# A change to a kernel

A Trainium2 kernel in raw Bass. Each change is traced through the code before it is run; then its result is given, and at the end why.

## The inputs

From the reference program:

~~~python
kernel_name = 'mk_cond_seq_d4_seqx_r4_a5e1bf'
~~~

The reference program's inputs, by name, type and shape:

~~~text
x: float32 [8, 512, 256]
cond_256: float32 [8, 64]
L0_cond_norm_w: float32 [256, 64]
L0_cond_up_w: float32 [2048, 256]
L0_cond_down_w: float32 [256, 1024]
L1_cond_Wd: float32 [128, 256]
L1_cond_bd: float32 [128]
L1_cond_Wu: float32 [256, 128]
L1_cond_bu: float32 [256]
L1_cond_Wdd: float32 [32768, 64]
L1_cond_bdd: float32 [32768]
L1_cond_Wdu: float32 [32768, 64]
L1_cond_bdu: float32 [32768]
L2_cond_attn_gamma_w: float32 [256, 64]
L2_cond_attn_beta_w: float32 [256, 64]
L2_cond_W_q: float32 [256, 256]
L2_cond_W_k: float32 [256, 256]
L2_cond_W_v: float32 [256, 256]
L2_cond_W_o: float32 [256, 256]
L2_cond_attn_alpha_w: float32 [256, 64]
L2_cond_ffn_gamma_w: float32 [256, 64]
L2_cond_ffn_beta_w: float32 [256, 64]
L2_cond_gate_w: float32 [1024, 256]
L2_cond_hidden_w: float32 [1024, 256]
L2_cond_out_w: float32 [256, 1024]
L2_cond_out_b: float32 [256]
L2_cond_ffn_alpha_w: float32 [256, 64]
L3_cond_weight: float32 [256]
L3_cond_bias: float32 [256]
L3_cond_lin_w: float32 [256, 64]
L3_cond_lin_b: float32 [256]
~~~

## The kernel

This version passes the check below. Parts that the changes do not touch are left out, as marked.

~~~python
from contextlib import ExitStack
import concourse.bass as bass
from concourse import mybir
F32 = mybir.dt.float32
F32R = mybir.dt.float32r
BF16 = mybir.dt.bfloat16
ACT = mybir.ActivationFunctionType
ALU = mybir.AluOpType
AX = mybir.AxisListType.X
P = 128
NB, L, D = 8, 512, 256
KD = D // P
C = 64
FF = 1024
KF = FF // P
BN = 128
NH, DH = 16, 16
GH = 4
NG = NH // GH
KT = L // P
NT = NB * KT
SLOTS = 6
QROWS = SLOTS * DH
SROWS = QROWS + 3
# ... lines 25 to 35 left out
def build(nc, x, xT, condT, cond_w, vec, up_wT, down_wT, gen_w, gen_base, gen_bias,
          wqT, wkT, wvT, woT, gate_wT, hid_wT, out_wT, outT):
    ctx = ExitStack()
    with ctx:
        names = [0]
        def sb(c, name, shape, dt=F32):
            names[0] += 1
            return c.enter_context(nc.sbuf_tensor(f"{name}_{names[0]}", shape, dt))
# ... lines 44 to 58 left out
        qo_dram = nc.dram_tensor("q_parts", [NB, QROWS, NH, L], BF16, kind="Internal").ap()
        ko_dram = nc.dram_tensor("k_parts", [NB, QROWS, NH, L], BF16, kind="Internal").ap()
        den_dram = nc.dram_tensor("denominators", [NB, NH, L], F32, kind="Internal").ap()
        rcp_dram = nc.dram_tensor("reciprocals", [NB, NH, L], F32, kind="Internal").ap()
# ... lines 63 to 68 left out
def quantised_block(nc, ctx, sb, pb, sem, x, xT, condT, cond_w, vec, up_wT, down_wT,
                    gen_w, gen_base, gen_bias, xres, gen, cv, vecs, c3, w2, afob, mean_w, eps6, eps5):
    with ctx:
        xtok = sb(ctx, "xtok", [P, NB, KT, D])
# ... lines 73 to 113 left out
        S = {n: sem(ctx, "a_" + n) for n in (
            "up_loaded down_loaded small_loaded cond_zeroed cond_loaded xT0_loaded xT1_loaded x0_loaded xT_loaded x_loaded "
            "chunk0_loaded chunk1_loaded base_loaded consts ident up_hi up_split down_abs wsum wq_chain down_q "
            "cond_ps cv cvx c3 sq_chain ssq r0sq r0 xs_f xs_hi xs gate_done gelu val_done h qchain q "
            "qT_ps qT down x1 x1T_ps x1T gen_ps gen basev").split()}
# ... lines 119 to 160 left out
        def _(act):
# ... lines 162 to 179 left out
            def squares(n0, n1):
                for n in range(n0, n1):
                    if n:
                        act.wait_ge(S["sq_chain"], n)
                    nc.scalar.activation(sq[:], xtok[:, n // KT, n % KT], ACT.Square,
# ... lines 185 to 191 left out
            squares(0, KT)
            roots(0, KT)
            def evac_qT(n):
                act.wait_ge(S["qT_ps"], n + 1)
                if not (isinstance(n, int) and n == 0):
# ... lines 197 to 203 left out
            for i, first, last in batches(act):
                for c in range(2):
                    for t in range(KT):
# ... lines 207 to 210 left out
                        if not first or u >= 3:
                            evac_x1T(n - 3, (2 * i + (u - 3) // KT) if u >= 3 else 2 * i - 1, (t - 3) % KT)
# ... lines 213 to 221 left out
                        if first and u == 2:
                            act.wait_ge(S["x_loaded"], 16 * (NB - 1))
                            squares(KT, 4 * KT)
                        if first and u == 3:
                            squares(4 * KT, NT)
                            roots(KT, NT)
# ... lines 228 to 233 left out
        def _(dve):
            def scaled_x(b):
                if isinstance(b, int):
# ... lines 237 to 240 left out
                if not (isinstance(b, int) and b == 0):
                    dve.wait_ge(S["xs_hi"], b)
                    dve.wait_ge(S["xs"], b)
                for k in range(KD):
                    ins = nc.vector.tensor_scalar(
                        xs_f[:, k], xres[:, bass.ds(b, 1), k].rearrange("p a t -> p (a t)"),
                        cv[:, C_NORM, k, bass.ds(b, 1)], None, ALU.mult)
                ins.then_inc(S["xs_f"], 1)
            def low_x(b, par):
                dve.wait_ge(S["xs_hi"], b + 1)
                if not (isinstance(b, int) and b < 2):
                    dve.wait_ge(S["val_done"], 4 * (b - 1))
                nc.vector.tensor_tensor(xs_lo[par][:], xs_f[:], xs_hi[par][:].bitcast(F32),
                                        ALU.subtract).then_inc(S["xs"], 1)
# ... lines 255 to 259 left out
            for k in range(KD):
# ... lines 261 to 263 left out
                ins = nc.vector.tensor_tensor(up_lo[:, k], up_raw[:, k], up_hi[:, k].bitcast(F32), ALU.subtract)
            ins.then_inc(S["up_split"], 1)
# ... lines 266 to 269 left out
            nc.vector.reciprocal(r0[:, 0:KT], rms[:, 0:KT]).then_inc(S["r0"], 1)
# ... lines 271 to 280 left out
            nc.vector.tensor_scalar(down_raw, down_raw, MAGIC, -1.0, ALU.subtract, ALU.max) \
# ... lines 282 to 299 left out
            def residual(n, b, t):
                dve.wait_ge(S["down"], n + 1)
                if not (isinstance(n, int) and n == 0):
# ... lines 303 to 307 left out
            for i, first, last in batches(dve):
                for c in range(2):
                    for t in range(KT):
                        u = 4 * c + t
                        n = 8 * i + u
                        if not first or u >= 2:
                            m = u - 2
                            residual(n - 2, (2 * i + m // KT) if m >= 0 else 2 * i - 1, m % KT)
# ... lines 316 to 337 left out
                        nc.vector.tensor_scalar(q[:], rnd[:], MAGIC, 127.0, ALU.subtract, ALU.min) \
# ... lines 339 to 341 left out
                        if first and u == 3:
                            dve.wait_ge(S["r0sq"], 2)
                            nc.vector.reciprocal(r0[:, KT:NT], rms[:, KT:NT]).then_inc(S["r0"], 1)
# ... lines 345 to 347 left out
                        if t == KT - 1:
# ... lines 349 to 358 left out
        def _(pe):
            pe.wait_ge(S["small_loaded"], 32)
            pe.wait_ge(S["cond_loaded"], 32)
            for m in range(8):
                for k in range(KD):
                    o = (m * KD + k) * NB
                    ins = nc.tensor.matmul(gen_ps[:, o:o + NB], condw[:, m, k * P:(k + 1) * P],
                                           cond_diag[0:C, 0, :], start=True, stop=True)
            ins.then_inc(S["cond_ps"], 1)
# ... lines 368 to 373 left out
            def up(ps, col, par, t):
                for half in range(2):
                    o = col + half * 512
                    steps = [(k, a, w) for k in range(KD)
                             for a, w in hi_lo_passes((xs_hi[par], xs_lo[par]), (up_hi, up_lo))]
                    for s, (k, a, w) in enumerate(steps):
                        ins = nc.tensor.matmul(ps[:, half * 512:(half + 1) * 512],
                                               a[:, k, t * P:(t + 1) * P], w[:, k, o:o + 512],
                                               start=s == 0, stop=s == len(steps) - 1)
                return ins
            def down(n):
                pe.wait_ge(S["qT"], n + 1)
                if not (isinstance(n, int) and n == 0):
                    pe.wait_ge(S["x1"], n)
                for k in range(KF):
                    ins = nc.tensor.matmul(y_ps[:, 0:D], qT[:, k], dq[:, k], start=k == 0, stop=k == KF - 1)
                ins.then_inc(S["down"], 1)
            def transpose_q(n):
                pe.wait_ge(S["q"], n + 1)
                if not (isinstance(n, int) and n == 0):
                    pe.wait_ge(S["qT"], n)
                for k in range(KF):
                    ins = nc.tensor.transpose(qT_ps[:, k], q[:, k * P:(k + 1) * P], ident_b[:])
                ins.then_inc(S["qT_ps"], 1)
            def transpose_x1(n):
                pe.wait_ge(S["x1"], n + 1)
                if not (isinstance(n, int) and n == 0):
                    pe.wait_ge(S["x1T"], n)
                for k in range(KD):
                    ins = nc.tensor.transpose(x1T_ps[:, k, 0:P], x1[:, k * P:(k + 1) * P], ident[:])
                ins.then_inc(S["x1T_ps"], 1)
            for i, first, last in batches(pe):
                for c in range(2):
                    for t in range(KT):
# ... lines 408 to 429 left out
                            else:
                                pe.wait_ge(S["gen"], 2 * i + c)
                        for m in range(8 * t, 8 * t + 8):
                            ins = nc.tensor.matmul(gen_ps[:, m * 16:(m + 1) * 16], chunk[c][:, m],
                                                   cond_diag[:].rearrange("p a b -> p (a b)"),
                                                   start=True, stop=True)
                        if t == KT - 1:
                            ins.then_inc(S["gen_ps"], 1)
            transpose_q(NT - 1)
            down(NT - 2)
            transpose_x1(NT - 2)
            down(NT - 1)
            transpose_x1(NT - 1)
def attention(nc, ctx, sb, pb, sem, wqT, wkT, wvT, woT, xres, gen, cv, vecs, mean_w, eps6,
              qo_dram, ko_dram, den_dram, rcp_dram):
    with ctx:
        w_hi = {n: sb(ctx, f"w{n}_hi", [P, KD, D], F32R) for n in "qko"}
        w_lo = {n: sb(ctx, f"w{n}_lo", [P, KD, D], F32R) for n in "qko"}
        wv = sb(ctx, "wv", [P, KD, D])
        g_hi = sb(ctx, "g_hi", [P, 512], F32R)
        g_lo = sb(ctx, "g_lo", [P, 512], F32R)
        hf = sb(ctx, "hf", [P, KD, L])
        m_hi = sb(ctx, "m_hi", [P, KD, L], F32R)
        m_lo = sb(ctx, "m_lo", [P, KD, L], F32R)
        rn = sb(ctx, "rn", [P, L])
# ... lines 455 to 466 stand in the diff
        mx = sb(ctx, "mx", [P, KT, GH])
        mr = sb(ctx, "mr", [P, KT, GH])
        mparts = sb(ctx, "mparts", [P, KT, 3, GH], BF16)
        mT = sb(ctx, "mT", [3 * GH, L], BF16)
        ident_b = sb(ctx, "identb", [P, P], BF16)
        st_ps = [pb(ctx, f"st_ps{i}", [P, 2, L]) for i in range(2)]
        mx_ps = [pb(ctx, f"mx_ps{i}", [P, L]) for i in range(2)]
# ... lines 474 to 482 stand in the diff
        ring = [sem(ctx, f"b_ring{g}_loaded") for g in range(NG)]
        mrow = [sem(ctx, f"b_mrow{g}_loaded") for g in range(NG)]
        block = ctx.enter_context(nc.Block())
        def iterations(eng):
            def flags(j):
                return (j, 0 <= j + 1 < NB, 0 <= j < NB, 0 <= j - 1 < NB, 0 <= j - 2 < NB)
            for j in (-1, 0, 1):
                yield flags(j)
            with eng.Fori(2, NB - 1) as j:
                yield (j, True, True, True, True)
            for j in (NB - 1, NB, NB + 1):
                yield flags(j)
        def wait(eng, name, count):
            if not (isinstance(count, int) and count <= 0):
                eng.wait_ge(S[name], count)
        def wait_apart(eng, name, count, held):
            if isinstance(count, int):
                return wait(eng, name, count)
            value = eng.to_reg(count)
            eng.wait_ge(*held)
            eng.wait_ge(S[name], value)
        def one(ap, i):
            return ap[:, bass.ds(i, 1)]
        def x_of(b, k):
            return one(xres, b)[:, :, k].rearrange("p a t -> p (a t)")
        def x_all(b):
            return one(xres, b).rearrange("p a k t -> p (a k) t")
        def head_of(j, i):
            return (j - 1, i + LEAD) if i + LEAD < NH else (j, i + LEAD - NH)
        def has_max(i, has_p, has_b):
            return has_b if i + LEAD < NH else has_p
        def split_group(i):
            h = (i + LEAD) % NH
            return h // GH if h % GH == GH - 1 else None
        @block.sync
        def _(sp):
            raw = pbuf[0][:].rearrange("p a k t -> p (a k t)")
            for n, w in enumerate((wqT, wkT, woT)):
                sp.dma_start(raw[:, n * 512:(n + 1) * 512].rearrange("p (k n) -> p k n", k=KD),
                             w.rearrange("(k p) n -> p k n", p=P)).then_inc(S["wload"], 16)
            sp.dma_start(wv[:], wvT.rearrange("(k p) n -> p k n", p=P)).then_inc(S["wvload"], 16)
# ... lines 524 to 530 stand in the diff
            def store_max(b, g):
                wait(sp, "mT", NG * b + g + 1)
                for part in range(3):
                    sp.dma_start(qring[QROWS + part:QROWS + part + 1, g], mT[part * GH:(part + 1) * GH, :]) \
                        .then_inc(mrow[g], 16)
            def store_parts(p, m):
                wait(sp, "qk_mid", 4 * p + m + 1)
                wait(sp, "qk_lo", 4 * p + m + 1)
# ... lines 539 to 546 stand in the diff
                    wait(sp, "on_lo", b)
                for a in range(GH):
                    h = GH * g + a
                    sp.dma_start(opk[(h % 8) * DH:(h % 8 + 1) * DH, h // 8, :], oaug[g % 2][32 * a:32 * a + DH, :]) \
                        .then_inc(S[f"opk{g % 2}_in"], 16)
                sp.dma_start(den_dram[bass.ds(b, 1), GH * g:GH * (g + 1), :].rearrange("a h q -> (a h) q"),
                             oaug[g % 2][DH:DH + 97:32, :]).then_inc(S[f"oden{g % 2}_out"], 16)
            def load_sums(f):
                for half in range(2):
                    wait_apart(sp, f"oden{half}_out", 16 * NG // 2 * (f + 1), (S["raw_lo"], 3))
                    sp.wait_ge(S["raw_lo"], 3)
                sp.dma_start(den, den_dram[bass.ds(f, 1)].rearrange("a h (c q) -> (a h c) q", q=NH * L // P)) \
                    .then_inc(S["den_in"], 16)
            def store_reciprocals(f):
                wait(sp, "den_r", f + 1)
                sp.dma_start(rcp_dram[bass.ds(f, 1)].rearrange("a h (c q) -> (a h c) q", q=NH * L // P), den) \
                    .then_inc(S["rcp_out"], 16)
            def spread_reciprocals(f, p):
                wait_apart(sp, "rcp_out", 16 * (f + 1), (S["raw_lo"], 3))
                sp.wait_ge(S["raw_lo"], 3)
                if p is not None:
                    wait(sp, "v_ps", 2 * (p + 1))
                for k in range(KD):
                    src = rcp_dram[bass.ds(f, 1), 8 * k:8 * k + 8, :].rearrange("a h q -> (a h) q")
                    sp.dma_start(hf[:, k], src.unsqueeze(1).broadcast_to([8, DH, L])).then_inc(S["rcp_in"], 16)
            for j, has_a, has_p, has_b, has_f in iterations(sp):
                b, p, f = j - 1, j, j - 2
                for i in range(NH):
# ... lines 575 to 582 left out
                    if i == 4 and has_f:
                        load_sums(f)
                    if 2 <= i < 6 and has_p:
                        store_parts(p, i - 2)
                    if i == 7 and has_f:
                        store_reciprocals(f)
                    if i == 7 and has_p:
                        load_ring(p, 0)
                    if i == 7 and has_f:
                        spread_reciprocals(f, p if has_p else None)
                    if i == 7 and has_p:
                        load_ring(p, 1)
                    if i == 10 and has_b:
                        store_heads(b, 0)
                    if i == 11 and has_p:
                        load_ring(p, 2)
                    if i == 11 and has_b:
                        store_heads(b, 1)
                    if i == 14 and has_p:
                        store_max(p, 0)
        @block.gpsimd
        def _(pool):
            nc.gpsimd.memset(ident_b[:], 0.0).then_inc(S["identity"], 1)
            pool.wait_ge(S["identity"], 1)
            nc.gpsimd.affine_select(out=ident_b[:], in_=ident_b[:], compare_op=ALU.not_equal, fill=1.0, base=0,
                                    pattern=[[-1, P]], channel_multiplier=1).then_inc(S["identity"], 1)
# ... lines 609 to 617 stand in the diff
                a, p, b, f = j + 1, j, j - 1, j - 2
                for i in range(NH):
                    if i == 0 and has_p:
                        wait(pool, "h_hi", p + 1)
# ... lines 622 to 634 stand in the diff
                            .then_inc(S["g_lo"], 1)
                    if i == 5 and has_a:
                        wait(pool, "x1_hi", a + 1)
                        sub(m_lo[:], x_all(a), m_hi[:].bitcast(F32)).then_inc(S["x1_lo"], 1)
                    if i == 8 and has_a:
                        wait(pool, "dn_hi", a + 1)
                        sub(dn_lo[:], tmp[:], dn_hi[:].bitcast(F32)).then_inc(S["dn_lo"], 1)
                    if i == 9 and has_f:
                        wait(pool, "on_hi", f + 1)
                        sub(m_lo[:], opk[:], m_hi[:].bitcast(F32)).then_inc(S["on_lo"], 1)
        @block.scalar
        def _(act):
            raw = pbuf[0][:].rearrange("p a k t -> p (a k t)")
            nc.scalar.preload_act_table_set("natural_log_exp_and_others")
            act.wait_ge(S["wload"], 48)
            for n, w in enumerate("qko"):
                nc.scalar.activation(w_hi[w][:].rearrange("p k n -> p (k n)"), raw[:, n * 512:(n + 1) * 512],
                                     ACT.Copy).then_inc(S["raw_hi"], 1)
            def copy(out, in_):
                return nc.scalar.activation(out, in_, ACT.Copy)
            def evac_heads(b, g):
                wait(act, "av_step", 4 * (NG * b + g + 1))
                wait(act, f"opk{g % 2}_in", 64 * (2 * b + g // 2))
                wait(act, f"oden{g % 2}_out", 16 * (2 * b + g // 2))
                copy(oaug[g % 2][:], av_ps[:]).then_inc(S["oaug"], 1)
            def evac_max(G, b, g):
                wait(act, "mt_ps", G + 1)
                if isinstance(G, int) and G == 0:
                    pass
                else:
                    pb_, pg = (b, g - 1) if g else (b - 1, NG - 1)
                    act.wait_ge(mrow[pg], 48 * (pb_ + 1))
                copy(mT[:], misc[0:3 * GH, 0:L // 2].bitcast(BF16)).then_inc(S["mT"], 1)
            def rsqrt(out, ps, ready, count, free_name, done_name):
                wait(act, ready, count)
                nc.scalar.activation(out, ps, ACT.Ln, bias=eps6[:]).then_inc(S[free_name], 1)
                wait_apart(act, free_name, count, (S["raw_hi"], 3))
                nc.scalar.activation(out, out, ACT.Exp, scale=-0.5).then_inc(S[done_name], 1)
            for j, has_a, has_p, has_b, has_f in iterations(act):
                a, p, b, f = j + 1, j, j - 1, j - 2
                for i in range(NH):
                    if i == 0 and has_p:
                        for k in range(KD):
                            wait(act, "t", KD * p + k + 1)
                            nc.scalar.activation(hf[:, k], hf[:, k], ACT.Identity,
                                                 bias=cv[:, C_BA, k, bass.ds(p, 1)]).then_inc(S["h"], 1)
# ... lines 681 to 689 stand in the diff
                    if i in (6, 7) and has_p:
                        u = i - 6
                        wait(act, "v_ps", 2 * p + u + 1)
                        wait(act, "vaug", KT * p)
                        copy(vtmp[:, 2 * u:2 * u + 2].rearrange("p t n -> p (t n)"), misc[:]).then_inc(S["vtmp"], 1)
                    if i == 8 and has_a:
                        wait(act, "l1d_ps", a + 1)
                        nc.scalar.activation(tmp[:], misc[:], ACT.Relu, bias=vecs[:, V_BD, 0:1]) \
                            .then_inc(S["dn_f"], 1)
                        wait(act, "dn_f", a + 1)
                        copy(dn_hi[:], tmp[:]).then_inc(S["dn_hi"], 1)
                    if i == 14 and has_a:
                        rsqrt(rn[:], misc[:], "suma_ps", a + 1, "lna", "rn")
                    if i == 15 and has_f:
                        rsqrt(one(gen, f).rearrange("p a n -> p (a n)"), misc[:], "sumf_ps", f + 1, "lnf", "rf")
                    if has_b:
                        h = NH * b + i
                        g = i // GH
                        if i % GH == 0:
                            wait(act, "av_step", 4 * (NG * b + g - 1))
                        if isinstance(b, int) and b == 0 and i == 0:
                            wait(act, "raw_lo", 3)
                        for half in range(2):
                            wait(act, "st_ready", 2 * h + half + 1)
                            nc.scalar.activation(pbuf[g % 2][:, i % GH, 2 * half:2 * half + 2], st_ps[half][:],
                                                 ACT.Exp, scale=float(DH) ** -0.5).then_inc(S["exp"], 1)
                    if i == 0 and has_p:
                        wait(act, "h", KD * (p + 1))
                        wait(act, "op_ps", 2 * f if not isinstance(f, int) else max(2 * f, 0))
                        copy(m_hi[:], hf[:]).then_inc(S["h_hi"], 1)
                    if i == 1 and has_a:
                        wait(act, "l1u_ps", 2 * a)
                        copy(g_hi[:], one(gen, a).rearrange("p a n -> p (a n)")).then_inc(S["g_hi"], 1)
                    if i in (2, 6, 10) and has_b:
                        g = (i + 2) // 4
                        evac_max(NG * b + g, b, g)
                    if i == 14 and has_p:
# ... lines 727 to 733 stand in the diff
                    if i == 11 and has_a:
                        if has_f:
                            wait(act, "on", f + 1)
                        wait_apart(act, "x2", KD * (a + 1), (S["raw_hi"], 3))
                        nc.scalar.activation(hf[:], x_all(a), ACT.Square).then_inc(S["sqa"], 1)
                    if i == 13 and has_f:
                        wait(act, "x3", KD * (f + 1))
                        if has_a:
                            wait(act, "addA", a + 1)
                        nc.scalar.activation(hf[:], x_all(f), ACT.Square).then_inc(S["sqf"], 1)
                    if i == 3 and has_f:
                        evac_heads(f, 3)
                    if i in (7, 11, 15) and has_b:
                        evac_heads(b, i // 4 - 1)
# ... lines 748 to 753 stand in the diff
                                        w_hi[w][:].rearrange("p k n -> p (k n)").bitcast(F32),
                                        ALU.subtract).then_inc(S["raw_lo"], 1)
            def split_max(G):
                wait(dve, "mt_ps", G)
                wait(dve, "mx_free", 16 * (G + 1))
                m3 = [mparts[:, :, n] for n in range(3)]
                nc.vector.tensor_scalar(m3[0], mx[:], -1.0, None, ALU.mult).then_inc(S["mchain"], 1)
                dve.wait_ge(S["mchain"], 4 * G + 1)
                nc.vector.scalar_tensor_tensor(out=mr[:], in0=mx[:], scalar=-1.0, in1=m3[0],
                                               op0=ALU.mult, op1=ALU.subtract).then_inc(S["mchain"], 1)
                dve.wait_ge(S["mchain"], 4 * G + 2)
                nc.vector.tensor_copy(m3[1], mr[:]).then_inc(S["mchain"], 1)
                dve.wait_ge(S["mchain"], 4 * G + 3)
                nc.vector.tensor_tensor(m3[2], mr[:], m3[1], ALU.subtract).then_inc(S["mchain"], 1)
            for j, has_a, has_p, has_b, has_f in iterations(dve):
                a, p, b, f = j + 1, j, j - 1, j - 2
                for i in range(NH):
                    def take_maxima(tiles):
                        if has_max(i, has_p, has_b):
                            mb, h = head_of(j, i)
                            for qt in tiles:
                                wait(dve, "mx_ready", KT * (NH * mb + h) + qt + 1)
                                nc.vector.tensor_reduce(mx[:, qt, h % GH:h % GH + 1], mx_ps[qt % 2][:], AX,
                                                        ALU.max).then_inc(S["mx_free"], 1)
                    take_maxima((0, 1))
                    if 2 <= i < 6 and has_p:
# ... lines 780 to 786 stand in the diff
                        nc.vector.scalar_tensor_tensor(out=x_of(a, k), in0=misc[:],
                                                       scalar=vecs[:, V_BU, k:k + 1], in1=x_of(a, k),
                                                       op0=ALU.add, op1=ALU.add).then_inc(S["x2"], 1)
                    if i in (12, 13) and has_f:
                        k = i - 12
                        wait(dve, "op_ps", KD * f + k + 1)
                        nc.vector.scalar_tensor_tensor(out=x_of(f, k), in0=misc[:],
                                                       scalar=cv[:, C_AA, k, bass.ds(f, 1)], in1=x_of(f, k),
                                                       op0=ALU.mult, op1=ALU.add).then_inc(S["x3"], 1)
                    if i == 14 and has_f:
                        wait(dve, "sqf", f + 1)
                        if has_a:
                            wait(dve, "suma_ps", a + 1)
                        nc.vector.tensor_tensor(tmp[:], hf[:, 0], hf[:, 1], ALU.add).then_inc(S["addF"], 1)
                    take_maxima((2, 3))
                    if has_max(i, has_p, has_b) and split_group(i) is not None:
                        mb, h = head_of(j, i)
                        split_max(NG * mb + split_group(i))
                    if i == 6 and has_f:
                        dve.wait_ge(S["den_in"], 16 * (f + 1))
                        nc.vector.reciprocal(den, den).then_inc(S["den_r"], 1)
                    if i == 8 and has_f:
                        dve.wait_ge(S["rcp_in"], 32 * (f + 1))
                        for par in range(2):
                            dve.wait_ge(S[f"opk{par}_in"], 128 * (f + 1))
                        nc.vector.tensor_tensor(opk[:], opk[:], hf[:], ALU.mult).then_inc(S["on"], 1)
                    if i == 12 and has_a:
                        wait(dve, "sqa", a + 1)
                        nc.vector.tensor_tensor(tmp[:], hf[:, 0], hf[:, 1], ALU.add).then_inc(S["addA"], 1)
                    if i == NH - 1 and has_a:
# ... lines 817 to 824 left out
        def _(pe):
            free = []
            def take_misc(name_after, count_after):
                for use in free:
                    wait(pe, *use)
                free[:] = [(name_after, count_after)]
            def product(out, stat, mov, ks):
                steps = [(k, s, m) for k in ks for s, m in hi_lo_passes(stat, mov)]
                for n, (k, s, m) in enumerate(steps):
                    ins = nc.tensor.matmul(out, s(k), m(k), start=n == 0, stop=n == len(steps) - 1)
                return ins
            def cut(t, c0, n):
                return lambda k: t[:, k, c0:c0 + n]
            moving = (cut(m_hi, 0, L), cut(m_lo, 0, L))
            def transposed_max(G, b):
                take_misc("mT", G + 1)
                pe.wait_ge(S["mchain"], 4 * (G + 1))
                for qt in range(KT):
                    out = misc[0:3 * GH, qt * P // 2:(qt + 1) * P // 2].bitcast(BF16)
                    ins = nc.tensor.transpose(out, mparts[:, qt].rearrange("p c h -> p (c h)"), ident_b[:])
                ins.then_inc(S["mt_ps"], 1)
            def max_scores(mb, h, qt):
                n = KT * (NH * mb + h) + qt
                wait(pe, "mx_free", n - 1)
                nc.tensor.matmul(mx_ps[qt % 2][:], qring[0:QROWS, h // GH, h % GH, qt * P:(qt + 1) * P],
# ... lines 850 to 856 stand in the diff
                a, p, b, f = j + 1, j, j - 1, j - 2
                if not isinstance(j, int):
                    free[:] = [("mT", NG * (j - 1) + 1)]
                elif j == NB - 1:
                    free[:] = [("lnf", j - 2)]
                for i in range(NH):
                    if has_max(i, has_p, has_b):
                        mb, h = head_of(j, i)
                        mg = h // GH
                        if h % GH == 0 or (isinstance(j, int) and j == 0 and i == NH - LEAD):
                            pe.wait_ge(ring[mg], 32 * (mb + 1))
                    if has_b and i % GH == 0:
                        pe.wait_ge(mrow[i // GH], 48 * (b + 1))
                    for half in range(2):
                        if has_max(i, has_p, has_b):
                            for qt in ((0, 1), (2,))[half]:
                                max_scores(mb, h, qt)
                        if has_b:
                            hh = NH * b + i
                            g = i // GH
                            wait(pe, "exp", 2 * hh + half - 1)
                            for c in range(2):
                                kt = 2 * half + c
                                ins = nc.tensor.matmul(st_ps[half][:, c], kring[0:SROWS, g, i % GH, kt * P:(kt + 1) * P],
                                                       qring[0:SROWS, g, i % GH, :], start=True, stop=True)
                            ins.then_inc(S["st_ready"], 1)
                    if has_max(i, has_p, has_b):
                        max_scores(mb, h, 3)
                    if i in (2, 6, 10) and has_b:
                        transposed_max(NG * b + (i + 2) // 4, b)
                    if i == 14 and has_p:
                        transposed_max(NG * p, p)
                    if (has_b and i >= GH) or (has_f and i < GH):
                        vb, g = (b, i // GH - 1) if i >= GH else (f, NG - 1)
                        kt = i % GH
                        G = NG * vb + g
                        if kt == 0:
                            wait(pe, "exp", 2 * GH * (G + 1))
                            wait(pe, "oaug", G)
# ... lines 896 to 902 stand in the diff
                        m = i - 1
                        take_misc("r1", 4 * p + m + 1)
                        wait(pe, "h_lo", p + 1)
                        n = "qk"[m // 2]
                        o = (m % 2) * P
                        product(misc[:], (cut(w_hi[n], o, P), cut(w_lo[n], o, P)), moving, range(KD)) \
                            .then_inc(S["qk_ps"], 1)
                    if i in (5, 6) and has_p:
                        take_misc("vtmp", 2 * p + i - 5 + 1)
                        for t in range(2):
                            kt = 2 * (i - 5) + t
                            for k in range(KD):
                                ins = nc.tensor.matmul(misc[:, t * D:(t + 1) * D], hf[:, k, kt * P:(kt + 1) * P],
                                                       wv[:, k], start=k == 0, stop=k == KD - 1)
                        ins.then_inc(S["v_ps"], 1)
                    if i == 7 and has_a:
                        take_misc("dn_f", a + 1)
                        wait(pe, "x1_lo", a + 1)
                        wait(pe, "g_lo", a + 1)
                        product(misc[:], (lambda k: g_hi[:, k * P:(k + 1) * P], lambda k: g_lo[:, k * P:(k + 1) * P]),
                                moving, range(KD)).then_inc(S["l1d_ps"], 1)
                    if i in (9, 10) and has_a:
                        k0 = i - 9
                        take_misc("x2", KD * a + k0 + 1)
                        wait(pe, "dn_lo", a + 1)
                        o = KD * P + k0 * P
                        product(misc[:], (lambda k: g_hi[:, o:o + P], lambda k: g_lo[:, o:o + P]),
                                (lambda k: dn_hi[:], lambda k: dn_lo[:]), range(1)).then_inc(S["l1u_ps"], 1)
                    if i in (11, 12) and has_f:
# ... lines 932 to 934 left out
                        product(misc[:], (cut(w_hi["o"], k0 * P, P), cut(w_lo["o"], k0 * P, P)), moving, range(KD)) \
                            .then_inc(S["op_ps"], 1)
                    if i == 13 and has_a:
                        take_misc("lna", a + 1)
                        wait(pe, "addA", a + 1)
                        nc.tensor.matmul(misc[:], mean_w[:], tmp[:], start=True, stop=True).then_inc(S["suma_ps"], 1)
                    if i == 14 and has_f:
                        take_misc("lnf", f + 1)
                        wait(pe, "addF", f + 1)
                        nc.tensor.matmul(misc[:], mean_w[:], tmp[:], start=True, stop=True).then_inc(S["sumf_ps"], 1)
def feed_forward(nc, ctx, sb, pb, sem, gate_wT, hid_wT, out_wT, xres, gen, cv, c3, w2,
                 afob, mean_w, eps5, outT):
    with ctx:
# ... lines 948 to 953 left out
        h_hi = sb(ctx, "hh_hi", [P, NB, KD, L], F32R)
        h_lo = sb(ctx, "hh_lo", [P, NB, KD, L], F32R)
# ... lines 956 to 970 left out
        S = {n: sem(ctx, "c_" + n) for n in (
            "gate_w hid_w out_w w_hi w_lo t h gate_done silu hid_done pf p_hi p_lo out_step "
            "y x4 xsum mean d sq sqsum var ln rstd e fin stored").split()}
# ... lines 974 to 980 left out
        def wait(eng, name, count):
            if not (isinstance(count, int) and count <= 0):
                eng.wait_ge(S[name], count)
# ... lines 984 to 1008 left out
        def _(act):
# ... lines 1010 to 1012 left out
            for b, makes, ends in batches(act):
                for f in range(KF):
# ... lines 1015 to 1032 left out
                    if f == 5 and ends:
                        wait(act, "var", b)
                        nc.scalar.activation(rstd[:], stat_ps[:], ACT.Ln, bias=eps5[:]).then_inc(S["ln"], 1)
                        wait(act, "ln", b)
# ... lines 1037 to 1043 left out
        def _(dve):
            def split_weights(n):
                src, hi, lo = weights[n]
                wait(dve, "w_hi", n + 1)
                nc.vector.tensor_tensor(flat(lo), src[:], flat(hi).bitcast(F32), ALU.subtract) \
                    .then_inc(S["w_lo"], 1)
            def normalise(b):
# ... lines 1051 to 1055 left out
                for k in range(KD):
                    wait(dve, "t", KD * b + k + 1)
                    nc.vector.tensor_scalar(part(h_hi, b, k), t[:, k], cv[:, C_BF, k, bass.ds(b, 1)], None,
                                            ALU.add).then_inc(S["h"], 1)
                for k in range(KD):
                    wait(dve, "h", 2 * KD * b + k + 1)
                    nc.vector.scalar_tensor_tensor(out=part(h_lo, b, k), in0=t[:, k],
                                                   scalar=cv[:, C_BF, k, bass.ds(b, 1)],
                                                   in1=part(h_hi, b, k).bitcast(F32),
                                                   op0=ALU.add, op1=ALU.subtract).then_inc(S["h"], 1)
# ... lines 1066 to 1070 left out
            for b, makes, ends in batches(dve):
                for f in range(KF):
# ... lines 1073 to 1079 left out
                    if f == 3 and ends:
                        wait(dve, "mean", b)
                        for k in range(KD):
                            nc.vector.tensor_tensor(d[:, k], x_of(b - 1, k), stat_ps[:], ALU.subtract) \
# ... lines 1084 to 1091 left out
                    if f == 5 and makes and not (isinstance(b, int) and b == NB - 1):
                        normalise(b + 1)
                    if makes:
# ... lines 1095 to 1101 left out
                        nc.vector.tensor_tensor(p_lo[f % 2][:], p_f[:], p_hi[f % 2][:].bitcast(F32), ALU.subtract) \
                            .then_inc(S["p_lo"], 1)
        @block.tensor
        def _(pe):
            def product(out, stat, mov, ks, first=True, last=True):
                steps = [(k, s, m) for k in ks for s, m in hi_lo_passes(stat, mov)]
                for n, (k, s, m) in enumerate(steps):
                    ins = nc.tensor.matmul(out, s(k), m(k), start=first and n == 0, stop=last and n == len(steps) - 1)
                return ins
            wait(pe, "w_lo", 3)
            for b, makes, ends in batches(pe):
                moving = (lambda k: part(h_hi, b, k), lambda k: part(h_lo, b, k))
                for f in range(KF):
                    n = KF * b + f
                    if makes:
                        if f == 0:
                            wait(pe, "h", 2 * KD * (b + 1))
                        wait(pe, "silu", n - 1)
                        product(gate_ps[f % 2][:], (lambda k: gate_hi[:, k, f * P:(f + 1) * P],
                                                    lambda k: gate_lo[:, k, f * P:(f + 1) * P]),
                                moving, range(KD)).then_inc(S["gate_done"], 1)
                        wait(pe, "pf", n - 1)
                        product(hid_ps[f % 2][:], (lambda k: hid_hi[:, k, f * P:(f + 1) * P],
                                                   lambda k: hid_lo[:, k, f * P:(f + 1) * P]),
                                moving, range(KD)).then_inc(S["hid_done"], 1)
                    if makes and f or ends and not f:
                        g = (f - 1) % KF
                        wait(pe, "p_lo", n)
                        if f == 1:
                            wait(pe, "y", KD * b)
                        for k in range(KD):
                            ins = product(out_ps[:, k], (lambda _: out_hi[:, g, k * P:(k + 1) * P],
                                                         lambda _: out_lo[:, g, k * P:(k + 1) * P]),
                                          (lambda _: p_hi[g % 2][:], lambda _: p_lo[g % 2][:]), range(1),
                                          g == 0, g == KF - 1)
# ... lines 1137 to 1143 stand in the diff
                        nc.tensor.matmul(stat_ps[:], mean_w[:], xsum[:], start=True, stop=True).then_inc(S["var"], 1)
def kernel(**inputs):
    import numpy as np
    from concourse import bacc
    from concourse.bass_utils import run_bass_kernel_spmd
    a = {n: np.asarray(v) for n, v in inputs.items()}
    t = lambda w: np.ascontiguousarray(w.T)
    fm = lambda v: v.reshape(KD, P).T
    bd = np.zeros((P, KD), np.float32)
    bd[:, 0] = a["L1_cond_bd"]
    vec = np.stack([bd, fm(a["L1_cond_bu"]), fm(a["L2_cond_out_b"]), fm(a["L3_cond_weight"]),
                    fm(a["L3_cond_bias"]), fm(a["L3_cond_lin_b"])], axis=1)
    cond_w = np.stack([t(a[n]) for n in (
        "L0_cond_norm_w", "L2_cond_attn_gamma_w", "L2_cond_attn_beta_w", "L2_cond_attn_alpha_w",
        "L2_cond_ffn_gamma_w", "L2_cond_ffn_beta_w", "L2_cond_ffn_alpha_w", "L3_cond_lin_w")])
    down = a["L1_cond_Wdd"].reshape(BN // 2, 2, KD, P, C).transpose(2, 0, 1, 4, 3)
    down = down.reshape(KD * 2, 32, P, P).transpose(0, 2, 1, 3)
    up = a["L1_cond_Wdu"].reshape(D // 2, 2, BN, C).transpose(0, 1, 3, 2)
    up = up.reshape(4, 32, P, P).transpose(0, 2, 1, 3)
    def both(wd, wu):
        return np.concatenate([wd.reshape(BN, KD, P).transpose(2, 1, 0).reshape(P, KD * BN),
                               wu.reshape(D, BN).T], axis=1)
    arrays = {
        "x": a["x"], "xT": a["x"].transpose(0, 2, 1), "condT": t(a["cond_256"]), "cond_w": cond_w, "vec": vec,
        "up_wT": t(a["L0_cond_up_w"]), "down_wT": t(a["L0_cond_down_w"]),
# ... lines 1169 to 1182 left out
~~~

## The check

Each version is built for the chip and then run in the instruction-level simulator with its race detector on. The run must end, and the outputs must be finite and agree with the reference within bounds. A version can fail by a data race, a semaphore race, a deadlock, NaN or inf, wrong values, a read of memory that it has not written, or a refusal by the build. The simulator fills memory that was never written with NaN and refuses most reads of bytes that still belong to an earlier tile.

## Change 1, to the kernel above

~~~diff
--- before.py
+++ after.py
@@ -455,12 +455,12 @@
         dn_hi = sb(ctx, "dn_hi", [P, L], F32R)
         dn_lo = sb(ctx, "dn_lo", [P, L], F32R)
         tmp = sb(ctx, "tmp", [P, L])
-        stage = sb(ctx, "stage", [P, 3, L], BF16)
+        stage = [sb(ctx, f"stage{i}", [P, 3, L], BF16) for i in range(2)]
         qring = sb(ctx, "qring", [P, NG, GH, L], BF16)
         kring = sb(ctx, "kring", [P, NG, GH, L], BF16)
         pbuf = [sb(ctx, f"pbuf{i}", [P, GH, KT, L]) for i in range(2)]
         vtmp = sb(ctx, "vtmp", [P, KT, D])
-        vaug = sb(ctx, "vaug", [P, KT, NH, 32])
+        vaug = sb(ctx, "vaug", [P, KT, NH, DH + 1])
         oaug = [sb(ctx, f"oaug{i}", [P, L]) for i in range(2)]
         opk = sb(ctx, "opk", [P, KD, L])
         den = rn[:, 0:NH * L // P]
@@ -474,9 +474,9 @@
         av_ps = pb(ctx, "av_ps", [P, L])
         misc = pb(ctx, "misc_ps", [P, L])
         S = {n: sem(ctx, "b_" + n) for n in (
-            "wload wvload raw_hi raw_lo setup identity "
+            "wload wvload av_zeroed raw_hi raw_lo setup identity "
             "x1_hi x1_lo g_hi g_lo l1d_ps dn_f dn_hi dn_lo l1u_ps x2 sqa addA suma_ps lna rn "
-            "t h h_hi h_lo qk_ps qk_hi r1 qk_mid qk_lo qk_out v_ps vtmp vaug "
+            "t h h_hi h_lo qk_ps qk_hi r1 qk_mid qk_lo qk0_out qk1_out v_ps vtmp vaug "
             "mx_ready mx_free msplit mchain mt_ps mT "
             "st_ready exp av_step oaug oden0_out oden1_out opk0_in opk1_in den_in den_r rcp_out rcp_in on on_hi on_lo op_ps x3 "
             "sqf addF sumf_ps lnf rf").split()}
@@ -524,7 +524,8 @@
             def load_ring(b, g):
                 if not (isinstance(b, int) and b == 0):
                     wait_apart(sp, "st_ready", 2 * (NH * (b - 1) + GH * (g + 1)), (S["raw_lo"], 3))
-                sp.wait_ge(S["qk_out"], 16 * 4 * SLOTS * (b + 1))
+                for par in range(2):
+                    sp.wait_ge(S[f"qk{par}_out"], 16 * 2 * SLOTS * (b + 1))
                 for dram, dst in ((qo_dram, qring), (ko_dram, kring)):
                     sp.dma_start(dst[0:QROWS, g], dram[bass.ds(b, 1), :, g * GH:(g + 1) * GH, :]
                                  .rearrange("a r h q -> (a r) h q")).then_inc(ring[g], 16)
@@ -539,8 +540,8 @@
                 dram, parts = ((qo_dram, Q_PART), (ko_dram, K_PART))[m // 2]
                 for s in range(SLOTS):
                     dst = dram[bass.ds(p, 1), s * DH:(s + 1) * DH, (m % 2) * 8:(m % 2) * 8 + 8, :]
-                    sp.dma_start(dst.rearrange("a d h q -> (a h) d q"), stage[:, parts[s], :]) \
-                        .then_inc(S["qk_out"], 16)
+                    sp.dma_start(dst.rearrange("a d h q -> (a h) d q"), stage[m % 2][:, parts[s], :]) \
+                        .then_inc(S[f"qk{m % 2}_out"], 16)
             def store_heads(b, g):
                 wait(sp, "oaug", NG * b + g + 1)
                 if g == 0:
@@ -609,9 +610,7 @@
             pool.wait_ge(S["identity"], 2)
             nc.gpsimd.memset(kring[QROWS:P], 1.0).then_inc(S["setup"], 1)
             pool.wait_ge(S["setup"], 1)
-            nc.gpsimd.memset(vaug[:], 0.0).then_inc(S["setup"], 1)
-            pool.wait_ge(S["setup"], 2)
-            nc.gpsimd.memset(vaug[:, :, :, DH:DH + 1], 1.0).then_inc(S["setup"], 1)
+            nc.gpsimd.memset(vaug[:], 1.0).then_inc(S["setup"], 1)
             def sub(out, a, b):
                 return nc.gpsimd.tensor_tensor(out, a, b, ALU.subtract)
             for j, has_a, has_p, has_b, has_f in iterations(pool):
@@ -622,13 +621,13 @@
                         sub(m_lo[:], hf[:], m_hi[:].bitcast(F32)).then_inc(S["h_lo"], 1)
                     if i < KT and has_b:
                         wait(pool, "vtmp", 2 * b + i // 2 + 1)
-                        wait_apart(pool, "av_step", 4 * (NG * b - 1) + i + 1, (S["setup"], 3))
+                        wait_apart(pool, "av_step", 4 * (NG * b - 1) + i + 1, (S["setup"], 2))
                         nc.gpsimd.tensor_copy(vaug[:, i, :, 0:DH], vtmp[:, i].rearrange("p (h d) -> p h d", d=DH)) \
                             .then_inc(S["vaug"], 1)
                     if 2 <= i < 6 and has_p:
                         m = i - 2
                         wait(pool, "qk_mid", 4 * p + m + 1)
-                        sub(stage[:, 2], tmp[:], stage[:, 1]).then_inc(S["qk_lo"], 1)
+                        sub(stage[m % 2][:, 2], tmp[:], stage[m % 2][:, 1]).then_inc(S["qk_lo"], 1)
                     if i == 1 and has_a:
                         wait(pool, "g_hi", a + 1)
                         sub(g_lo[:], one(gen, a).rearrange("p a n -> p (a n)"), g_hi[:].bitcast(F32)) \
@@ -681,9 +680,8 @@
                     if 2 <= i < 6 and has_p:
                         m = i - 2
                         wait(act, "qk_ps", 4 * p + m + 1)
-                        if not (isinstance(p, int) and p == 0 and m == 0):
-                            act.wait_ge(S["qk_out"], 16 * SLOTS * (4 * p + m))
-                        copy(stage[:, 0], misc[:]).then_inc(S["qk_hi"], 1)
+                        wait(act, f"qk{m % 2}_out", 16 * SLOTS * (2 * p + m // 2))
+                        copy(stage[m % 2][:, 0], misc[:]).then_inc(S["qk_hi"], 1)
                     if i == 5 and has_a:
                         wait(act, "qk_ps", 4 * a)
                         copy(m_hi[:], x_all(a)).then_inc(S["x1_hi"], 1)
@@ -727,7 +725,7 @@
                         evac_max(NG * p, p, 0)
                     if 2 <= i < 6 and has_p:
                         wait(act, "r1", 4 * p + i - 2 + 1)
-                        copy(stage[:, 1], tmp[:]).then_inc(S["qk_mid"], 1)
+                        copy(stage[i % 2][:, 1], tmp[:]).then_inc(S["qk_mid"], 1)
                     if i == 9 and has_f:
                         wait(act, "on", f + 1)
                         copy(m_hi[:], opk[:]).then_inc(S["on_hi"], 1)
@@ -748,6 +746,7 @@
         @block.vector
         def _(dve):
             raw = pbuf[0][:].rearrange("p a k t -> p (a k t)")
+            nc.vector.memset(av_ps[:], 0.0).then_inc(S["av_zeroed"], 1)
             for n, w in enumerate("qko"):
                 wait(dve, "raw_hi", n + 1)
                 nc.vector.tensor_tensor(w_lo[w][:].rearrange("p k n -> p (k n)"), raw[:, n * 512:(n + 1) * 512],
@@ -780,7 +779,7 @@
                         m = i - 2
                         wait(dve, "qk_hi", 4 * p + m + 1)
                         wait(dve, "qk_lo", 4 * p + m)
-                        nc.vector.tensor_tensor(tmp[:], misc[:], stage[:, 0], ALU.subtract).then_inc(S["r1"], 1)
+                        nc.vector.tensor_tensor(tmp[:], misc[:], stage[m % 2][:, 0], ALU.subtract).then_inc(S["r1"], 1)
                     if i in (10, 11) and has_a:
                         k = i - 10
                         wait(dve, "l1u_ps", KD * a + k + 1)
@@ -850,7 +849,8 @@
                                  kring[0:QROWS, h // GH, h % GH, :], start=True, stop=True) \
                     .then_inc(S["mx_ready"], 1)
             pe.wait_ge(S["identity"], 2)
-            pe.wait_ge(S["setup"], 3)
+            pe.wait_ge(S["setup"], 2)
+            pe.wait_ge(S["av_zeroed"], 1)
             wait(pe, "raw_lo", 3)
             pe.wait_ge(S["wvload"], 16)
             for j, has_a, has_p, has_b, has_f in iterations(pe):
@@ -896,7 +896,7 @@
                         if g == 0:
                             wait(pe, "vaug", KT * vb + kt + 1)
                         for c in range(GH):
-                            ins = nc.tensor.matmul(av_ps[32 * c:32 * c + 32, :], vaug[:, kt, GH * g + c, :],
+                            ins = nc.tensor.matmul(av_ps[32 * c:32 * c + DH + 1, :], vaug[:, kt, GH * g + c, :],
                                                    pbuf[g % 2][:, c, kt, :], start=kt == 0, stop=kt == KT - 1)
                         ins.then_inc(S["av_step"], 1)
                     if 1 <= i < 5 and has_p:
@@ -1137,7 +1137,6 @@
                         ins.then_inc(S["out_step"], 1)
                     if f == 2 and ends:
                         wait(pe, "xsum", b)
-                        wait(pe, "ln", b - 1)
                         nc.tensor.matmul(stat_ps[:], mean_w[:], xsum[:], start=True, stop=True).then_inc(S["mean"], 1)
                     if f == 4 and ends:
                         wait(pe, "sqsum", b)
~~~

### Trace

1. The hunks in order.
   - `stage` becomes two `[P, 3, L]` BF16 buffers. `vaug` shrinks to `[P, KT, NH, 17]`.
   - Semaphores: `av_zeroed` is new, and `qk_out` splits into `qk0_out` and `qk1_out`.
   - `load_ring` waits for both parities at 16·2·SLOTS·(b+1). `store_parts` reads `stage[m % 2]` and increments `qk{m % 2}_out`.
   - Pool setup: one memset of `vaug` to 1.0, so `setup` ends at 2. The held value falls from 3 to 2, and the pool subtraction uses `stage[m % 2]`.
   - Scalar: the high copy waits for its parity, and the middle copy goes to `stage[i % 2]`.
   - Vector: `av_ps` is memset to 0, and `r1` reads `stage[m % 2]`.
   - Tensor: waits for `setup` 2 and `av_zeroed` 1. The AV matmul writes 17 rows per column group.
   - Feed-forward: `wait(pe, "ln", b - 1)` before the mean matmul is removed.

2. Space. The extra `stage` costs 3·512·2 = 3072 bytes per partition. `vaug` goes from 4·16·32·4 = 8192 to 4·16·17·4 = 4352, saving 3840. The sum shrinks by 768 bytes. The attention list gains two semaphores, leaving roughly 70 names there against the 256 on the core, of which some are reserved.

3. Is a `stage` slot overwritten while its DMAs still read it? The high copy waits `16 * SLOTS * (2 * p + m // 2)`. For p=0, m=0 and 1 the count is 0 and the wait is skipped; both slots are fresh. For p=0, m=2 it is 96 on `qk0_out`, exactly the six stores of m=0. For p=3, m=1 it is 576 on `qk1_out`: six earlier uses of 96 each. For p=7, m=3 it is 1440, or 15 uses. Each parity has 2p + m//2 earlier uses, so the count is full every time.

4. Can later increments meet that wait early? Stores of the same parity are issued after `qk_mid` and `qk_lo` of their own m. Those follow the high copy of that m, which follows this wait. Only earlier stores can contribute, and the whole count is required, which answers the Trainium skill's warning (DMA: Bandwidth & Descriptors) about partial counts from DMAs sharing a semaphore.

5. Do the part writers agree on the slot? The middle copy has `stage[i % 2]` with i = m + 2, the same parity as m. Part 1 and part 2 are written after part 0 through `r1`, `qk_mid` and `qk_lo`. The old readers of part 0 (`r1`) and part 1 (pool) completed before the stores of m−2, through `qk_lo`. `tmp` remains single: `wait(dve, "qk_lo", 4 * p + m)` holds the next `r1` until pool has read it, and pool waited for the scalar read through `qk_mid`. All three parts stay ordered.

6. Does `load_ring` see all parts? Each batch gives each parity 2·6 DMAs, 192 increments. The wait is 192·(b+1): for b=0 192, for b=4 960, for b=7 1536. `load_ring(p, 0)` at i=7 follows the stores at i=2..5, and the next batch's stores sit behind it in the sync queue. The remaining ring call is in a part left out; any repeat of a threshold already waited for has nothing new to race with.

7. `setup` now has two increments: `kring` and `vaug`. The tensor wait is 2 and the held pair is 2, so no printed wait demands a third. For b=0 the pool copy's `av_step` counts are −3 to 0, so `wait_apart` skips everything. Could that copy overtake the `vaug` memset? It waits `vtmp`, from a scalar copy after `v_ps`, from the PE after `setup` 2. The memset is complete first. The copy fills columns 0..15, and column 16 keeps 1.0, which is the denominator column.

8. The AV matmul. The stationary slice has 17 contiguous columns, and the output `32 * c:32 * c + DH + 1` has 17 rows at starts 0, 32, 64, 96. The shapes agree and those are the column tile starts the Trainium skill allows (TensorE). Row 16 of each group receives the denominator, as `oaug[g % 2][DH:DH + 97:32, :]` expects.

9. Who writes rows 17..31, since `copy(oaug[g % 2][:], av_ps[:])` reads all 128? The vector memset does, one full bank of FP32, a legal vector write. Does `start=True` destroy these zeros? The Trainium skill (PSUM) says that flag clears bits, not data, and inactive rows keep their data. No matmul names those rows later, so their set bits do no harm.

10. Is the memset apart from other users of the bank? The PE waits `av_zeroed` 1 before any matmul in the phase, and the scalar read follows `av_step`. The vector memset waits for nothing and delays the weight splits only. `raw_lo` then needs `raw_hi`, which does not need the PE, so no cycle appears. Reuse of `av_ps` still goes through `oaug`.

11. The removed wait. In trip b, Ln at f=5 reads `stat_ps` for item b−1. The next writer is the mean matmul of trip b+1 at f=2. Could it overwrite before Ln reads? Scalar executes `wait(act, "ln", b)` right after that Ln, so everything later in the scalar stream follows its completion. In trip b+1 at f=2, the PE has passed `wait(pe, "silu", n - 1)` with n = 8(b+1)+2, count 8(b+1)+1. That includes the silu of item 8(b+1), issued by scalar in trip b+1, after the Ln. For b=1: count 17, silu number 16, of trip 2. A middle trip b=4 gives 41, silu number 40, of trip 5.

12. The tail trip, b=NB=8, makes nothing, so no silu wait is executed. At f=0 the PE runs `wait(pe, "p_lo", n)` with n=64, covering the product of trip 7, f=7. That product needs the gate activation of item 63, which scalar issues after trip 7's Ln at f=5 and its `ln` wait. The mean matmul at f=2 follows. The silu and product lines are left out, but their semaphores and stream position carry this order. The first mean, in trip 1, had a removed count of 0. The race suspicion closes.

13. Weighing: the stage counts, ring counts, setup counts and zeroed rows all agree. The riskiest new access is the mean matmul into `stat_ps` without `ln`. It is closed by `wait(pe, "silu", n - 1)` together with scalar's own `wait(act, "ln", b)`, and by `p_lo` in the tail. The forecast is that the version passes.

Verdict before the run: it passes the check (chance of passing: 90 in 100).

### Result

The version passed the check.

## Why change 1 passed

A near version failed with a data race:

~~~text
RaceCondition: Serialization hazard (Pool instruction with Q7 core 0 writing SBUF partitions 96-111 then Pool instruction with Q7 core 6 writing SBUF partitions 96-111): the earlier instruction is Pool instruction #17 and engine Pool is only synchronized with Pool instructions through #16 when the current instruction issues; two Q7 cores both reading, or both writing, the same 16 SBUF partitions at the same time can corrupt data and hang the Pool engine (seen on trn2 hardware). Make the Pool engine wait for the earlier instruction's completion before it issues the current one.
Earlier instruction:
[cut]
~~~

From that version to this one:

~~~diff
--- before.py
+++ after.py
@@ -610,4 +610,5 @@
             pool.wait_ge(S["identity"], 2)
             nc.gpsimd.memset(kring[QROWS:P], 1.0).then_inc(S["setup"], 1)
+            pool.wait_ge(S["setup"], 1)
             nc.gpsimd.memset(vaug[:], 1.0).then_inc(S["setup"], 1)
             def sub(out, a, b):
~~~

The place that could most easily have broken is the Pool setup. `nc.gpsimd.memset(kring[QROWS:P], 1.0)` starts at partition QROWS = 6·16 = 96. Q7 cores are counted from the operand's start partition, so core 0 writes partitions 96 to 111. `nc.gpsimd.memset(vaug[:], 1.0)` starts at 0, so its core 6 writes the same sixteen partitions.

The two tensors are different, and no data passes between the memsets. Even so, the message states the rule that decides the case: two Q7 cores must not both write the same 16 SBUF partitions at the same time, and Pool must wait for the earlier instruction's completion. The Trainium skill (GPSIMD Engine Reference) adds that consecutive Pool instructions are no barrier between cores.

`pool.wait_ge(S["setup"], 1)` between the memsets supplies that completion. The near version differs only by lacking this line. Its message names core 0 and then core 6 on 96-111, which fits this pair.

The change dropped only the later `pool.wait_ge(S["setup"], 2)`, together with the column memset that it guarded.

Two other risks close in the printed code. Each `stage` slot waits for all its earlier stores. Rows 17 to 31 of each `av_ps` group are zeroed behind `av_zeroed`.

The trace in hindsight. The forecast rests on steps 3 to 6 for the split stage, 7 to 10 for `vaug` and `av_ps`, and 11 and 12 for the removed `ln` wait.

The gap is in step 7. It counts `setup` to 2 and orders the `vaug` memset before the later copy, but never compares the two memsets' start partitions, 96 and 0. It also never names the kept `pool.wait_ge(S["setup"], 1)`. Step 13 therefore ranks another access as riskiest.

Steps 11 and 12 rest partly on left-out silu and product lines, and step 6 notes an unseen ring call. The pass agrees with these orders in the simulator; on the chip they are not run.

To carry over. When Pool setup memsets are merged or their waits thinned, compare the start partitions of neighbouring Pool instructions. If different Q7 cores write the same sixteen partitions, check that a completion wait stands between them, even when the tensors differ.
